# A change to a kernel

A Trainium2 kernel in raw Bass. Each change is traced through the code before it is run; then its result is given, and at the end why.

## The inputs

From the reference program:

~~~python
kernel_name = 'mk_cond_seq_d4_seqx_r4_e9a80c'
~~~

The reference program's inputs, by name, type and shape:

~~~text
x: float32 [4, 512, 288]
cond_1152: float32 [4, 288]
L0_cond_w_adaln: float32 [288, 1728]
L0_cond_b_adaln: float32 [1728]
L0_cond_w_qkv: float32 [288, 864]
L0_cond_b_qkv: float32 [864]
L0_cond_w_proj: float32 [288, 288]
L0_cond_b_proj: float32 [288]
L0_cond_w_gate: float32 [288, 4]
L0_cond_w1: float32 [4, 288, 1152]
L0_cond_b1: float32 [4, 1152]
L0_cond_w2: float32 [4, 1152, 288]
L0_cond_b2: float32 [4, 288]
L1_cond_W_qkv: float32 [288, 864]
L1_cond_b_qkv: float32 [864]
L1_cond_W_proj: float32 [288, 288]
L1_cond_b_proj: float32 [288]
L1_cond_W_fc1: float32 [288, 1152]
L1_cond_b_fc1: float32 [1152]
L1_cond_W_fc2: float32 [1152, 288]
L1_cond_b_fc2: float32 [288]
L1_cond_W_ada: float32 [288, 1728]
L1_cond_b_ada: float32 [1728]
L2_cond_P: float32 [288, 64]
L2_cond_W: float32 [2016, 288]
L2_cond_b: float32 [2016]
L3_cond_ln1_w: float32 [288]
L3_cond_ln1_b: float32 [288]
L3_cond_wq: float32 [288, 288]
L3_cond_wk: float32 [288, 288]
L3_cond_wv: float32 [288, 288]
L3_cond_wo: float32 [288, 288]
L3_cond_wo_b: float32 [288]
L3_cond_ln2_w: float32 [288]
L3_cond_ln2_b: float32 [288]
L3_cond_fc1_w: float32 [288, 1152]
L3_cond_fc1_b: float32 [1152]
L3_cond_fc2_w: float32 [1152, 288]
L3_cond_fc2_b: float32 [288]
L3_cond_ada_w: float32 [288, 1728]
L3_cond_ada_b: float32 [1728]
~~~

## The kernel

This version passes the check below. Parts that the changes do not touch are left out, as marked.

~~~python
from contextlib import ExitStack
import numpy as np
import concourse.bass as bass
from concourse import mybir
ALU = mybir.AluOpType
ACT = mybir.ActivationFunctionType
AX = mybir.AxisListType
F32 = mybir.dt.float32
F32R = mybir.dt.float32r
I32 = mybir.dt.int32
B, N, C = 4, 512, 288
NH = 16
HD = C // NH
HID = 4 * C
NE = 4
RD = 64
P = 128
TT = N // P
KC = 3
CW = C // KC
REP = 4
CR = C - 2 * P
# ... lines 23 to 25 left out
AHEAD = 3
HG = 4
NG = NH // HG
HT = P // HD
QT = -(-2 * NH // HT)
QR = [HD * min(HT, 2 * NH - HT * i) for i in range(QT)]
# ... lines 32 to 36 left out
NL = 3
MOD = 6 * C
COL_LN = QT
# ... lines 40 to 48 stand in the diff
        0: [(0, "B", [("LN1a", 0)]), (0, "C", [("V", 0)]), (1, "A", [("LN1b", 0)]), (1, "B", [("V", 1)]), (1, "C", [("LN1c", 0)]),
            (2, "A", [("V", 2), ("LN1d", 0)]), (2, "B", [("LN1e", 0)]), (2, "C", [("V", 3), ("LN1f", 0)]), (3, "A", [("LN1g", 0)]),
            (3, "B", [("LN1h", 0)])],
        1: [(0, "A", [("T1", 0)]), (0, "B", [("T1", 1)]), (0, "C", [("T1", 2)]), (1, "A", [("P", 0)]), (1, "B", [("P", 1), ("pj", 0)]),
            (1, "C", [("pj", 1)]), (2, "A", [("pj", 2), ("pj", 3)]), (2, "C", [("LN2a", 0)]), (3, "A", [("LN2b", 0)]), (3, "B", [("LN2c", 0)]),
            (3, "C", [("LN2d", 0)])],
        2: [(0, "A", [("LN2e", 0)]), (0, "B", [("LN2f", 0)]), (0, "C", [("LN2g", 0)]), (1, "A", [("LN2h", 0)]), (1, "C", [("T2", 0)]),
            (2, "A", [("T2", 1)]), (2, "C", [("T2", 2)]), (3, "B", [("lg", 0)])],
        3: [(1, "B", [("lt", 0)]), (2, "A", [("top2", 0)])],
    }[g]
    for kt_, p, w in own:
        work.setdefault((kt_, p), []).extend(w)
    out = []
    for kind, arg in work.get((kt, place), []):
        if kind == "P" and g and not nxt:
            continue
        if kind == "R" and g + arg >= NG and not nxt:
            continue
        if kind in ("on", "rb", "ob") and g == 0 and not prev:
            continue
        if kind[:3] in ("T1", "LN1") and not nxt:
# ... lines 70 to 78 stand in the diff
        for kt in range(TT):
            tile(g, kt, (0, 1))
            others(g, kt, "A")
# ... lines 82 to 85 left out
def banks_of_other_work():
    table = {}
    n = 0
# ... lines 89 to 99 stand in the diff
def weights_at(j, first, last):
    return [k for k, at, when in ((0, 6, last), (1, 0, first), (2, 4, first)) if when and j == at]
def wait_alone(eng, sem, value, passed):
    eng.wait_ge(sem, value)
    eng.sem_inc(passed, 1)
def kernel_body(nc, a, out):
# ... lines 106 to 108 left out
    with ExitStack() as ctx:
# ... lines 110 to 114 left out
        def keep(name, shape, dt=F32):
            t, base[0] = put(name, shape, dt, base[0])
            return t
# ... lines 118 to 126 left out
        cols = keep("cols", [P, NL, NCOL])
        modcol = keep("modcol", [P, NL, 4, KC, B])
        ident = keep("ident", [P, P])
        lowmask = keep("lowmask", [P, TT, NE, NE])
        onesr = keep("onesr", [2, CR], F32R)
        wgate = keep("wgate", [P, KC, NE])
        masks = keep("masks", [P, 2])
# ... lines 134 to 150 left out
        selden = keep("selden", [P, HG])
        nmT = keep("nmT", [2 * HG, N], F32R)
        cw = keep("cw", [P, B * TT, NE])
        tk = keep("tk", [P, 4, TT, NE])
        tkm = keep("tkm", [P, 2, TT])
        tkc = keep("tkc", [P, 2, TT, NE, NE])
# ... lines 157 to 168 stand in the diff
        oT, at = put("oT", [P, NG, N], F32, at)
        pT, at = put("pT", [P, 2 * HG, N], F32, at)
        shared = at
# ... lines 172 to 202 left out
        eye8, at = put("eye8", [RD, 2, B, RD], F32, at)
        assert at <= nc.sbuf_usable_end
        ps = ctx.enter_context(nc.psum_tensor("ps", [P, 8, N], F32))
        def bank(i):
            return ps[:, i, :]
        names = """ld_const ld_x ld_cond ld_wf0 ld_wf1 ld_ada0 ld_ada1 ld_skew ld_gate ld_w ld_p silu_done
            skew_mm skew_out skew_stored0 skew_stored1 sk_tr sk_dve ex_mm ex_ev mod_mm mod_cp mod_rep mod_stored mod_tr md_step
            ln1_step ln2_step xn1_ready xn2_ready xc1_ready xc2_ready tr1_done tr2_done h1_ready h2_ready
            h1r_done h1h_done wq_hi wq_ready qk_mm hi_done lo_done qk_st stack_ld0 stack_ld1 stack_ld2 stack_ld3 ones_ld
            v_mm v_ready max_mm mx_done nh_done nm_ready nm_tr nmT_ready nm_ld0 nm_ld1 st_mm exp_done pv_done
            oc_done on_mm rec_done rbc_ready ob_tr oT_ready pj_mm xa_g xa_done
# ... lines 214 to 220 stand in the diff
        @block.sync
        def _(sp):
# ... lines 223 to 229 stand in the diff
                src = a["w_skew"][:, k * 1024:(k + 1) * 1024]
                sp.dma_start(wf[0:CW, k % 2, 0:2, :], src[0:2 * CW].rearrange("(c p) n -> p c n", p=CW)).then_inc(S[f"ld_wf{k % 2}"], 16)
                sp.dma_start(wf[:, k % 2, 2, :], src[2 * CW:C + 1]).then_inc(S[f"ld_wf{k % 2}"], 16)
            def load_ada(l):
                src = a["w_ada"][l]
                sp.dma_start(ada[0:CW, l % 2, 0:2, :], src[0:2 * CW].rearrange("(c p) n -> p c n", p=CW)).then_inc(S[f"ld_ada{l % 2}"], 16)
                sp.dma_start(ada[:, l % 2, 2, :], src[2 * CW:C + 1]).then_inc(S[f"ld_ada{l % 2}"], 16)
# ... lines 237 to 253 left out
            for l in range(NL):
                if l == 2:
                    sp.wait_ge(S["xr_done"], TT * B)
# ... lines 257 to 259 left out
                else:
                    sp.wait_ge(S["fc2_mm"], NJ * B * (NE + l - 1) + 3)
                if l:
                    sp.wait_ge(S["xm_done"], TT * B * (NE + l - 1))
                sp.dma_start(gates[:, :, :], modd[l, :, 2 * C:3 * C].partition_broadcast(P)).then_inc(S["ld_gate"], 16)
                sp.dma_start(ks[4 * HD:4 * HD + 2, :, :].rearrange("r h (t n) -> r (h t) n", n=CR).bitcast(F32),
                             onesr[:, :].bitcast(F32).unsqueeze(1).to_broadcast([2, NH * N // CR, CR])).then_inc(S["ones_ld"], 16)
                def store_tile(i, tile):
# ... lines 268 to 271 left out
                    for part, done in enumerate(("hi_done", "lo_done")):
                        wait_alone(sp, S[done], i * QT + (tile + 1), S["sp_passed"])
                        sp.dma_start(qkd[o:o + QR[tile] // HD, part], qk[0:QR[tile], tile % 2, part, :].bitcast(F32)).then_inc(S["qk_st"], 16)
                    wait_alone(sp, S["qk_st"], i * 32 * QT + 32 * (tile + 1), S["sp_passed"])
                def stack(i, g):
# ... lines 277 to 281 left out
                    for to, row, src in ((qs, 0, qkd[o:o + HG]), (qs, 2, qkd[o:o + HG]), (ks, 0, qkd[o + HG:o + 2 * HG]),
                                         (ks, 2, qkd[o + HG:o + 2 * HG, 1:2]), (ks, 3, qkd[o + HG:o + 2 * HG, 0:1])):
                        src = src.rearrange("h a d n -> (a d) h n")
                        sp.dma_start(to[HD * row:HD * row + src.shape[0], heads, :].bitcast(F32), src).then_inc(S[f"stack_ld{g}"], 16)
                def maxima(G, g):
                    sp.wait_ge(S["nmT_ready"], G + 1)
                    for row in range(2):
                        sp.dma_start(qs[4 * HD + row:4 * HD + row + 1, HG * g:HG * g + HG, :].bitcast(F32),
                                     nmT[HG * row:HG * row + HG, :].bitcast(F32)).then_inc(S[f"nm_ld{g % 2}"], 16)
# ... lines 291 to 330 left out
            with sp.Fori(0, B) as b:
                sp.wait_ge(S["xm_done"], b * TT + (TT * B * (NE + 1) + TT))
                sp.dma_start(out.rearrange("b (t p) c -> p (b t) c", p=P)[:, bass.ds(b * TT, TT), :],
                             xres[:, bass.ds(b * TT, TT), :]).then_inc(S["out_done"], 16)
            sp.wait_ge(S["out_done"], 16 * B)
# ... lines 336 to 404 stand in the diff
            pe.sem_inc(S["tr2_done"], 2 * KC)
            pe.sem_inc(S["pv_done"], 16)
            pe.sem_inc(S["fc2_mm"], 3)
            pe.wait_ge(S["silu_done"], 2)
            for n in range(8):
# ... lines 410 to 412 left out
                    pe.wait_ge(S["skew_out"], n - 3)
                for c in range(KC):
                    k = CW + (c == KC - 1)
# ... lines 416 to 422 stand in the diff
                if l:
                    pe.wait_ge(S["mod_cp"], 4 * l)
                for n in range(4):
                    for c in range(KC):
                        k = CW + (c == KC - 1)
                        ins = mm(ps[0:B, 4 + n, 0:MC], silu[0:k, c, :], ada[0:k, l % 2, c, n * MC:(n + 1) * MC],
# ... lines 429 to 454 left out
            def double(n):
                pe.wait_ge(S["ex_ev"], TAYLOR + n)
                e = (TAYLOR - 1 + n) % 2
# ... lines 458 to 463 stand in the diff
                def bank_free(kind, key, sem, value):
                    n = BANK[kind, key]
                    if n in reads:
                        pe.wait_ge(S[reads[n][0]], reads[n][1])
                    reads[n] = (sem, value)
                    return n
                def qk_tile(i, tile):
                    n = bank_free("P", tile, "lo_done", i * QT + (tile + 1))
# ... lines 472 to 502 left out
                def turn_layernorm(which, c, i):
                    ready, done, read = (("xn1_ready", "tr1_done", "h1r_done"), ("xn2_ready", "tr2_done", "h2_ready"))[which - 1]
# ... lines 505 to 511 left out
                    ins.then_inc(S[done], 1)
# ... lines 513 to 519 left out
                def gate_logits(i, bb):
                    n = bank_free("lg", 0, "lg_cp", i + 1)
                    pe.wait_ge(S["h2_ready"], i * KC + KC)
                    for c in range(KC):
                        ins = mm(ps[0:NE, n, :], wgate[:, c, :], h2T[:, c, bass.ds(bb * N, N)], start=(c == 0), stop=(c == KC - 1))
                    ins.then_inc(S["lg_mm"], 1)
                def turn_logits(i):
                    n = bank_free("lt", 0, "tk_in", i + 1)
                    wait_alone(pe, S["lg_cp"], i + 1, S["pe_passed"])
# ... lines 529 to 534 stand in the diff
                    for i in which:
                        u = NU * g + qt * HG + i
                        v = u - first
# ... lines 538 to 561 left out
                def tiles(g, kt, which):
                    for i in which:
                        score_tiles(g, kt, (i,))
# ... lines 565 to 571 stand in the diff
                            turn_maxima(g + arg)
                        elif kind == "on":
                            row_sums(g + arg)
                        elif kind == "ob":
                            turn_reciprocals(g + arg)
# ... lines 577 to 580 left out
                        elif kind == "pj":
                            projection(arg, it - 1)
                        elif kind == "T2":
                            turn_layernorm(2, arg, it - 1)
                        elif kind == "lg":
# ... lines 586 to 591 stand in the diff
                    elif g or prev:
                        value_products(g - 1, TT - 1)
                def all_read():
                    for sem, value in reads.values():
                        pe.wait_ge(S[sem], value)
                def start():
                    if l == 1:
                        pe.wait_ge(S["evac_done"], TT * B * NE + TT)
                    if l == 2:
                        pe.wait_ge(S["xr_done"], TT * B)
# ... lines 602 to 647 left out
            def fc2(p, first, it, j):
# ... lines 649 to 651 left out
                for t in range(TT):
                    if j == 0:
                        pe.wait_ge(S["evac_done"], it * TT + (t + 1))
                    for n, (g, w) in enumerate(((gh, w2h), (gh, w2l), (gl, w2h))):
# ... lines 656 to 662 stand in the diff
                        fc1(p, first, it, j)
                    if j == 1 and prev:
# ... lines 665 to 673 stand in the diff
                pe.wait_ge(S["u_cp"], 1)
                for b in range(B):
                    ins = mm(ps[0:RD, 4 + b, 0:C], GE[:, b, :], hU[:, :], start=True, stop=True)
                ins.then_inc(S["eu_mm"], 1)
                pe.wait_ge(S["eu_cp"], 1)
            def rotation():
                pe.wait_ge(S["evac_done"], TT * B * (NE + 1) + TT)
                for b in range(B):
                    if b in (0, B - 1):
                        pe.wait_ge(S["xm_done"], TT * (B * NE + b + 1))
                    for c in range(KC):
                        if b:
                            pe.wait_ge(S["xt_cp"], (b - 1) * KC + (c + 1))
                        for t in range(TT):
                            ins = tr(ps[0:CW, c, t * P:(t + 1) * P], xres[:, b * TT + t, c * CW:(c + 1) * CW], ident[:, :])
                        ins.then_inc(S["xt_tr"], 1)
                    if b:
                        pe.wait_ge(S["z_cp"], b)
                    for c in range(KC):
                        pe.wait_ge(S["xt_cp"], b * KC + (c + 1))
                        ins = mm(ps[0:RD, 3, :], U[:, c, :], xT[:, c, :], start=(c == 0), stop=(c == KC - 1))
                    ins.then_inc(S["z_mm"], 1)
                    pe.wait_ge(S["z_cp"], b + 1)
                    for t in range(TT):
                        if b:
                            pe.wait_ge(S["xr_done"], (b - 1) * TT + t + 1)
                        ins = mm(ps[:, 4 + t, 0:C], zT[:, t * P:(t + 1) * P], EUt[:, b, :], start=True, stop=True)
                        ins.then_inc(S["r_mm"], 1)
            for l in range(NL):
# ... lines 703 to 707 left out
                with pe.Fori(1, B - 1) as b:
                    attention_work(l, b, True, True)[1]()
                attention_work(l, B - 1, True, False)[1]()
                attention_work(l, B - 1, True, False)[2]()
                if l == 1:
# ... lines 713 to 721 stand in the diff
            A = nc.scalar.activation
            act.sem_inc(S["exp_done"], 2)
            act.sem_inc(S["oc_done"], 1)
# ... lines 725 to 727 left out
            A(silu[0:CW, :, :], silu[0:CW, :, :], ACT.Silu).then_inc(S["silu_done"], 1)
            for n in range(8):
# ... lines 730 to 732 left out
                A(vsb[:, n % 2, :], ps[0:B, n % 4, :], ACT.Copy).then_inc(S["skew_out"], 1)
                act.wait_ge(S["skew_out"], n + 1)
                act.dma_start(vd[:, n * 512:(n + 1) * 512], vsb[:, n % 2, :]).then_inc(S[f"skew_stored{n % 2}"], 16)
            def qkv_weights_high(l):
                act.wait_ge(S["ld_w"], 48 * (l + 1))
                A(wqh[:, :, :], wqraw[:, 0:2, :], ACT.Copy).then_inc(S["wq_hi"], 1)
                A(wqt[:, :], wqraw[:, 2, :], ACT.Copy).then_inc(S["wq_hi"], 1)
            for l in range(NL):
# ... lines 741 to 745 left out
                for n in range(4):
                    act.wait_ge(S["mod_mm"], 4 * l + n + 1)
                    A(modsb[:, n * (MOD // 4):(n + 1) * (MOD // 4)], ps[0:B, 4 + n, 0:MOD // 4], ACT.Copy).then_inc(S["mod_cp"], 1)
                act.wait_ge(S["mod_cp"], 4 * l + 4)
                A(modx[:, :, :].rearrange("b s (r c) -> b s r c", c=CR), modsb[:, :].rearrange("b (s c) -> b s c", c=C)[:, :, 2 * P:C].unsqueeze(2)
                  .to_broadcast([B, 6, REP, CR]), ACT.Copy).then_inc(S["mod_rep"], 1)
                act.dma_start(modd[l], modsb[:, :]).then_inc(S["mod_stored"], 16)
            def hidden_tile(l, e, it, j):
                act.wait_ge(S["fc1_mm"], it * NJ + (j + 1))
                act.wait_ge(S["gl_done"], it * NJ + (j + 1))
                act.wait_ge(S["fc2_mm"], it * NJ + (j + 1))
# ... lines 757 to 762 stand in the diff
                if NQ * p + k:
                    act.wait_ge(S["w1_ready"], NQ * p + k)
                A(w1h[:, :, o], w1raw[:, 0:2, o], ACT.Copy).then_inc(S["hi_w"], 1)
                A(w1t[:, :], w1raw[:, 2, o], ACT.Copy).then_inc(S["hi_w"], 1)
                A(w2h[:, NJP * k:NJP * (k + 1), :], w2raw[:, NJP * k:NJP * (k + 1), :], ACT.Copy).then_inc(S["hi_w"], 1)
            def attention_work(l, b, prev, nxt):
                G, it = b * NG + B * NG * l, b + B * l
                def high_part(i, tile):
# ... lines 771 to 774 left out
                    A(qk[0:rows, tile % 2, 0, :], ps[0:rows, BANK["P", tile], :], ACT.Identity, bias=cols[0:rows, l, tile:tile + 1]).then_inc(S["hi_done"], 1)
                def maxima_out(g):
# ... lines 777 to 779 left out
                    A(nmT[:, :], ps[0:2 * HG, BANK["R", g % NG], :], ACT.Copy).then_inc(S["nmT_ready"], 1)
                def layernorm_out(which, c, i, bb):
# ... lines 782 to 787 left out
                    A(dst, ps[:, BANK[f"T{which}", c], :], ACT.Identity, bias=modcol[:, l, 2 * which - 2, c, bass.ds(bb, 1)],
                      scale=modcol[:, l, 2 * which - 1, c, bass.ds(bb, 1)]).then_inc(S[("h1r_done", "h2_ready")[which - 1]], 1)
                def split_high(c, i):
                    act.wait_ge(S["h1r_done"], i * KC + (c + 1))
                    A(hTh[:, c, :], hTraw[:, c, :], ACT.Copy).then_inc(S["h1h_done"], 1)
                def spread_reciprocals(g):
                    act.wait_ge(S["rec_done"], G + (g + 1))
                    A(rbc[:, :, :, :], rsm[:, :, :].unsqueeze(3).to_broadcast([P, TT, HG, 32]), ACT.Copy).then_inc(S["rbc_ready"], 1)
                def sums_out(g):
                    act.wait_ge(S["pv_done"], G * TT + (TT * (g + 1) + 16))
                    act.wait_ge(S["oT_ready"], G + (g + 1))
                    A(oc[:, :], bank(4), ACT.Copy).then_inc(S["oc_done"], 1)
                def exps(g, kt, which):
                    if not nxt and g == NG - 1 and kt == TT - 1 and which[0] == 0:
                        weights_high(0 if l == 0 else NE + l - 1, 0)
                    for i in which:
                        act.wait_ge(S["st_mm"], G * NU + (NU * g + kt * HG + i + 1))
                        act.wait_ge(S["pv_done"], G * TT + (TT * g + kt + 15))
                        A(pT[:, kt % 2 * HG + i, :], bank(2 + i % 2), ACT.Exp, scale=SCALE).then_inc(S["exp_done"], 1)
                def logits_out(i):
                    act.wait_ge(S["lg_mm"], i + 1)
                    A(lgT[:, :], ps[0:NE, BANK["lg", 0], :], ACT.Copy).then_inc(S["lg_cp"], 1)
# ... lines 810 to 818 stand in the diff
                        elif kind == "T1":
                            layernorm_out(1, arg, it + 1, b + 1)
                            split_high(arg, it + 1)
                        elif kind == "rb":
                            spread_reciprocals(g + arg)
# ... lines 824 to 852 left out
            def mlp(l, e, p, b, first, last, done=0):
                it = b + B * p
                for j in range(NJ):
                    for k in weights_at(j, first, last):
# ... lines 857 to 862 stand in the diff
                        for c in range(KC):
                            act.wait_ge(S["xt_tr"], b * KC + c + 1)
                            if b:
                                act.wait_ge(S["z_mm"], b)
                            A(xT[:, c, :], ps[0:CW, c, :], ACT.Copy).then_inc(S["xt_cp"], 1)
                        act.wait_ge(S["z_mm"], b + 1)
                        if b:
                            act.wait_ge(S["r_mm"], b * TT)
                        A(zT[:, :], ps[0:RD, 3, :], ACT.Copy).then_inc(S["z_cp"], 1)
# ... lines 872 to 881 left out
                if l == 1:
                    act.wait_ge(S["u_tr"], 1)
                    A(hU[:, :], ps[0:RD, 3, 0:C], ACT.Copy).then_inc(S["u_cp"], 1)
                    act.wait_ge(S["eu_mm"], 1)
                    A(EUt[:, :, :], ps[0:RD, 4:8, 0:C], ACT.Copy).then_inc(S["eu_cp"], 1)
# ... lines 887 to 896 left out
        def _(dve):
            V = nc.vector
            dve.sem_inc(S["evac_done"], TT)
            dve.sem_inc(S["oT_ready"], 1)
# ... lines 901 to 907 stand in the diff
                def step(ins, wait=True):
                    k[0] += 1
                    ins.then_inc(ln, 1)
                    if wait:
                        wait_alone(dve, ln, i * LN_STEPS + k[0], S["dve_passed"])
                var, y, u, w = (nwt[:, n, :] for n in range(4))
                for part in parts:
# ... lines 915 to 931 left out
                    if part in "gh":
                        for t in (0, 1) if part == "g" else (2, 3):
                            V.tensor_scalar(xn[:, t, 0:C], xrow(b, t), mv[:, t, 0:1], y[:, t:t + 1],
                                            ALU.subtract, ALU.mult).then_inc(S[f"xn{which}_ready"], 1)
                    if part == "h":
                        dve.wait_ge(S[f"xn{which}_ready"], i * TT + TT)
                        V.tensor_copy(xn[:, :, C:KC * P].rearrange("p t (r c) -> p t r c", c=CR),
                                      xn[:, :, 2 * P:C].unsqueeze(2).to_broadcast([P, TT, REP - 1, CR])).then_inc(S[f"xc{which}_ready"], 1)
# ... lines 940 to 943 left out
            for l in range(NL):
                dve.wait_ge(S["mod_tr"], l + 1)
                tp = ps[:, 0, 0:4 * KC * B].rearrange("p (s c b) -> p s c b", s=4, c=KC)
                for s in (0, 2):
                    for c in range(KC):
                        lnw = cols[:, l, COL_LN + 3 * s + c:COL_LN + 3 * s + c + 1]
                        lnb = cols[:, l, COL_LN + 3 * s + KC + c:COL_LN + 3 * s + KC + c + 1]
                        V.tensor_scalar(modcol[:, l, s + 1, c, :], tp[:, s + 1, c, :], 1.0, lnw, ALU.add, ALU.mult).then_inc(S["md_step"], 1)
                        V.tensor_scalar(stats[:, 0, 0:B], tp[:, s + 1, c, :], 1.0, lnb, ALU.add, ALU.mult).then_inc(S["md_step"], 1)
                        k = (l * 2 + s // 2) * KC + c
                        dve.wait_ge(S["md_step"], 3 * k + 2)
                        V.tensor_tensor(modcol[:, l, s, c, :], stats[:, 0, 0:B], tp[:, s, c, :], ALU.add).then_inc(S["md_step"], 1)
                        dve.wait_ge(S["md_step"], 3 * k + 3)
            def qkv_weights_low(l):
                dve.wait_ge(S["wq_hi"], 2 * (l + 1))
                V.tensor_tensor(wql[:, 0:2, :], wqraw[:, 0:2, :], wqh[:, :, :].bitcast(F32), ALU.subtract)
                V.scalar_tensor_tensor(out=wql[:, 2, :], in0=wqt[:, :].bitcast(F32), scalar=masks[:, 1:2], in1=wqraw[:, 2, :],
                                       op0=ALU.mult, op1=ALU.add).then_inc(S["wq_ready"], 1)
# ... lines 962 to 964 left out
            V.tensor_tensor(skew[:, :, :], skew[:, :, :], vt, ALU.subtract).then_inc(S["sk_dve"], 1)
            dve.wait_ge(S["sk_dve"], 1)
            for h in range(2):
                V.tensor_scalar(sx[:, h, :, :], skew[:, :, :], (1 - 2 * h) * 2.0 ** -DOUBLINGS, None, ALU.mult).then_inc(S["sk_dve"], 1)
# ... lines 969 to 971 left out
            V.scalar_tensor_tensor(out=flat(ey[:, 0]), in0=flat(sx[:, :, :, :]), scalar=1.0 / TAYLOR, in1=flat(eye8[:, :, :, :]),
                                   op0=ALU.mult, op1=ALU.add).then_inc(S["ex_ev"], 1)
# ... lines 974 to 996 left out
            def split_input(i, b):
                if not (isinstance(i, int) and i == 0):
                    dve.wait_ge(S["fc1_mm"], i * NJ)
                for c in range(KC):
                    V.tensor_copy(hh[:, c, :], h2T[:, c, bass.ds(b * N, N)]).then_inc(S["hh_done"], 1)
                for c in range(KC):
                    dve.wait_ge(S["hh_done"], i * KC + (c + 1))
                    src = h2T[:, c, bass.ds(b * N, N)]
                    if c < 2:
                        V.tensor_tensor(hl[:, c, :], src, hh[:, c, :].bitcast(F32), ALU.subtract).then_inc(S["hs_done"], 1)
                    else:
                        V.scalar_tensor_tensor(out=hl[:, c, :], in0=hh[:, c, :].bitcast(F32), scalar=masks[:, 0:1], in1=src,
                                               op0=ALU.mult, op1=ALU.add).then_inc(S["hs_done"], 1)
            def weights_low(p, k):
# ... lines 1011 to 1014 left out
                V.scalar_tensor_tensor(out=w1l[:, 2, o], in0=w1t[:, :].bitcast(F32), scalar=masks[:, 1:2], in1=w1raw[:, 2, o],
                                       op0=ALU.mult, op1=ALU.add).then_inc(S["w1_ready"], 1)
                dve.wait_ge(S["hi_w"], n + 3)
                V.tensor_tensor(w2l[:, q, :], w2raw[:, q, :], w2h[:, q, :].bitcast(F32), ALU.subtract).then_inc(S["w2_ready"], 1)
            def attention_work(l, b, prev, nxt):
                G, it = b * NG + B * NG * l, b + B * l
                def low_part(i, tile):
                    dve.wait_ge(S["hi_done"], i * QT + (tile + 1))
                    rows, slot = QR[tile], tile % 2
                    V.scalar_tensor_tensor(out=qk[0:rows, slot, 1, :], in0=ps[0:rows, BANK["P", tile], :], scalar=cols[0:rows, l, tile:tile + 1],
                                           in1=qk[0:rows, slot, 0, :].bitcast(F32), op0=ALU.add, op1=ALU.subtract).then_inc(S["lo_done"], 1)
                def split_h1(i, c):
                    dve.wait_ge(S["h1h_done"], i * KC + (c + 1))
                    if c < 2:
                        V.tensor_tensor(hTl[:, c, :], hTraw[:, c, :], hTh[:, c, :].bitcast(F32), ALU.subtract).then_inc(S["h1_ready"], 1)
                    else:
                        V.scalar_tensor_tensor(out=hTl[:, c, :], in0=hTh[:, c, :].bitcast(F32), scalar=masks[:, 0:1], in1=hTraw[:, c, :],
                                               op0=ALU.mult, op1=ALU.add).then_inc(S["h1_ready"], 1)
                def maxima(g, qt, which, first):
                    for i in which:
                        dve.wait_ge(S["max_mm"], G * NU + (NU * g + qt * HG + i + 1))
                        V.tensor_reduce(mx[:, g % NG, qt, i:i + 1], bank(MAX_BANKS[(NU * g + qt * HG + i - first) % 3]), AX.X, ALU.max).then_inc(S["mx_done"], 1)
                def negate(g):
                    dve.wait_ge(S["mx_done"], G * NU + NU * (g + 1))
                    V.tensor_scalar(nm[:, g % NG, :, 0:HG], mx[:, g % NG, :, :], -1.0, None, ALU.mult).then_inc(S["nh_done"], 1)
                    dve.wait_ge(S["nh_done"], G + (g + 1))
                    V.scalar_tensor_tensor(out=nm[:, g % NG, :, HG:2 * HG], in0=mx[:, g % NG, :, :], scalar=-1.0,
                                           in1=nm[:, g % NG, :, 0:HG].bitcast(F32), op0=ALU.mult, op1=ALU.subtract).then_inc(S["nm_ready"], 1)
                def v_out(t):
                    dve.wait_ge(S["v_mm"], it * TT + (t + 1))
                    dve.wait_ge(S["pv_done"], it * 16 + 16)
                    V.tensor_tensor(vaug[:, t, :, 0:HD], ps[:, BANK["V", t], 0:C].rearrange("p (h d) -> p h d", h=NH),
                                    vbias[:, :].rearrange("p (h d) -> p h d", h=NH), ALU.add).then_inc(S["v_ready"], 1)
                def reciprocals(g):
                    dve.wait_ge(S["on_mm"], G + (g + 1))
                    V.reciprocal(rsm[:, :, :].rearrange("p t h -> p (t h)"), ps[:, BANK["on", g % NG], 0:NU]).then_inc(S["rec_done"], 1)
                def normalise(g):
                    dve.wait_ge(S["ob_tr"], G + (g + 1))
                    V.tensor_tensor(oT[:, g % NG, :], ps[:, BANK["ob", g % NG], :], oc[:, :], ALU.mult).then_inc(S["oT_ready"], 1)
                def residual(t, i, bb):
                    dve.wait_ge(S["pj_mm"], i * TT + (t + 1))
                    V.tensor_tensor(tmpx[:, :], ps[:, BANK["pj", t], 0:C], gate_row(bb), ALU.mult).then_inc(S["xa_g"], 1)
                    dve.wait_ge(S["xa_g"], i * TT + (t + 1))
                    V.tensor_tensor(xrow(bb, t), xrow(bb, t), tmpx[:, :], ALU.add).then_inc(S["xa_done"], 1)
                    dve.wait_ge(S["xa_done"], i * TT + (t + 1))
                def tiles(g, kt, which):
                    if not nxt and g == NG - 1 and kt == TT - 1 and which[0] == 0:
                        weights_low(0 if l == 0 else NE + l - 1, 0)
                    if g + 2 < NG or nxt:
                        maxima(g + 2, kt, which, 2 * NU)
# ... lines 1065 to 1071 stand in the diff
                            split_h1(it + 1, arg)
                        elif kind == "on":
                            reciprocals(g + arg)
                        elif kind == "ob":
                            normalise(g + arg)
# ... lines 1077 to 1119 left out
            def top2(b, lt_bank):
                k = [0]
                def step(ins, wait=True):
                    k[0] += 1
                    ins.then_inc(S["tk_step"], 1)
                    if wait:
                        dve.wait_ge(S["tk_step"], b * 9 + k[0])
                dve.wait_ge(S["lg_tr"], b + 1)
                lg, e1, rank, sel = (tk[:, i, :, :] for i in range(4))
# ... lines 1129 to 1131 left out
                V.tensor_tensor(e1, lg, tkm[:, 0, :].unsqueeze(2).to_broadcast([P, TT, NE]), ALU.subtract).then_inc(S["tk_in"], 1)
# ... lines 1133 to 1164 left out
            def mlp(l, e, p, b, prev, next_batch, first, last, ahead=False, done=0):
                it = b + B * p
                for j in range(NJ):
                    for k in weights_at(j, first, last):
                        weights_low(p + (k == 0), k)
                    if j == NJ - 1 and next_batch is not None:
                        split_input(it + 1, next_batch)
                    if ahead and j < 8:
                        if j == 0:
                            dve.wait_ge(S["xm_done"], TT * B * (NE - 1) + TT)
                        layernorm(1, B * (l + 1), 0, EPS[l + 1], "abcdefgh"[j])
                    if j >= done:
                        hidden_low(it, j)
                    if prev is not None:
                        if j == 1:
                            bias_out(prev[0], it - 1)
                        if 2 <= j < 2 + TT:
                            add_mlp(l, prev[1], it - 1, prev[2], j - 2)
# ... lines 1183 to 1188 left out
                            V.tensor_tensor(xres[:, b * TT + t, :], xres[:, b * TT + t, :], ps[:, 4 + t, 0:C], ALU.add).then_inc(S["xr_done"], 1)
# ... lines 1190 to 1216 left out
def kernel(**inputs):
# ... lines 1218 to 1244 left out
    cols = np.zeros((P, NL, NCOL), f)
# ... lines 1246 to 1252 left out
    iu, ju = np.triu_indices(RD, k=1)
    w_skew = np.zeros((C + 1, RD * RD), f)
    w_skew[:C, iu * RD + ju] = x["L2_cond_W"].T
    w_skew[C, iu * RD + ju] = x["L2_cond_b"]
    low = np.zeros((P, TT, NE, NE), f)
# ... lines 1258 to 1263 stand in the diff
    eye8[np.arange(RD), :, :, np.arange(RD)] = 1
    arrays = {
        "x": x["x"], "condT": x["cond_1152"].T, "w_gate": chunks(x["L0_cond_w_gate"], 1),
        "w_ada": np.stack([np.concatenate([w, b[None]], 0) for w, b in zip(ada_w, ada_b)]),
        "w_skew": w_skew, "P": x["L2_cond_P"], "cols": cols,
        "wqkv": np.stack([chunks(by_group(w), REP) for w in qkv_w]), "wproj": np.stack([split_heads(w, b) for w, b in zip(proj_w, proj_b)]),
        "vbias": np.stack([qb[2 * C:] for qb in qkv_b]),
# ... lines 1271 to 1277 stand in the diff
    aps = {k: nc.dram_tensor(f"in_{k}", v.shape, mybir.dt.from_np(v.dtype), kind="ExternalInput").ap() for k, v in arrays.items()}
    out = nc.dram_tensor("out", (B, N, C), F32, kind="ExternalOutput").ap()
    kernel_body(nc, aps, out)
    r = run_bass_kernel_spmd(nc, [{f"in_{k}": v for k, v in arrays.items()}], core_ids=[0])
    return r.results[0]["out"]
~~~

## The check

Each version is built for the chip and then run in the instruction-level simulator with its race detector on. The run must end, and the outputs must be finite and agree with the reference within bounds. A version can fail by a data race, a semaphore race, a deadlock, NaN or inf, wrong values, a read of memory that it has not written, or a refusal by the build. The simulator fills memory that was never written with NaN and refuses most reads of bytes that still belong to an earlier tile.

## Change 1, to the kernel above

~~~diff
--- before.py
+++ after.py
@@ -40,9 +40,12 @@
 COL_FC = COL_LN + 4 * KC
 NCOL = COL_FC + NE * NJ
 LN_STEPS = 20
-HH_START, HH_FWD, HH_BWD = 4, 27, 7
+FWD_KT = (0, 2)
+FWD_J = (2, 6)
+FWD_AT = B * NG * len(FWD_KT)
+assert FWD_AT + NE * B * len(FWD_J) == RD and B * NG * TT == RD
 RSQRT_MAGIC = 0x5F3759DF
-def other_work(g, kt, place, prev, nxt, moe):
+def other_work(g, kt, place, prev, nxt, l):
     work = {(kt_, p): list(w) for kt_, p, w in (
         (0, "A", [("P", (4, None, 2, 3)[g])] if g != 1 else []), (1, "A", [("R", 1)]), (1, "C", [("on", -1)]), (2, "A", [("rb", -1)]), (2, "B", [("ob", -1)]))}
     own = {
@@ -70,9 +73,11 @@
             continue
         if kind[:3] in ("pj", "T2", "LN2", "lg", "lt", "top") and not prev:
             continue
-        if kind in ("lg", "lt", "top2") and not moe:
+        if kind in ("lg", "lt", "top2") and l:
             continue
         out.append((kind, arg))
+    if place == "B" and (l == 0 and kt in FWD_KT or l == 1):
+        out.append(("HH", g * TT + kt if l else g * len(FWD_KT) + FWD_KT.index(kt)))
     return out
 def walk(tile, others, pv):
     for g in range(NG):
@@ -89,11 +94,15 @@
     for g in range(NG):
         for kt in range(TT):
             for place in "ABC":
-                for kind, arg in other_work(g, kt, place, True, True, True):
-                    if kind[:2] in ("LN", "to", "rb"):
+                for kind, arg in other_work(g, kt, place, True, True, 0):
+                    if kind[:2] in ("LN", "to", "rb", "HH"):
                         continue
                     table[kind, (g + arg) % NG if kind in ("R", "on", "ob") else arg] = 6 + n % 2
                     n += 1
+                for l in range(2):
+                    for kind, arg in other_work(g, kt, place, True, True, l):
+                        if kind == "HH":
+                            table["HH%d" % l, arg] = 6 + (n - 1) % 2
     return table
 BANK = banks_of_other_work()
 MAX_BANKS = (0, 1, 5)
@@ -157,12 +166,16 @@
         U = keep("U", [CW, KC, RD])
         GE = keep("GE", [RD, B, RD])
         hA = keep("hA", [CW, KC, RD])
-        hV = keep("hV", [CW, KC, RD])
         hp = keep("hp", [CW, KC, RD])
-        hr = keep("hr", [CW, 2 * RD])
         hR = keep("hR", [CW, 2 * RD])
+        hu = keep("hu", [CW, RD])
+        hvc = keep("hvc", [CW, KC])
         hC = keep("hC", [CW, RD])
-        hs = keep("hs", [CW, 16])
+        hS = keep("hS", [CW, RD])
+        hs = keep("hs", [CW, 8])
+        hmask = keep("hmask", [CW, KC, RD])
+        hv = keep("hv", [CW, 2, KC])
+        he = keep("he", [CW, 2])
         region = base[0]
         qs, at = put("qs", [P, NH, N], F32R, region)
         ks, at = put("ks", [P, NH, N], F32R, at)
@@ -214,7 +227,7 @@
             lg_mm lg_cp lg_tr tk_step tk_in tk_exp tk_r cw_ready
             ld_wp0 ld_wp1 ld_wp2 ld_b2 hi_w w1_ready w2_ready hh_done hs_done
             fc1_mm gf_done gh_done gl_done fc2_mm evac_done gm_done xm_done
-            hh_step u_tr u_cp eu_mm eu_cp xc_done xt_tr xt_cp z_mm z_cp r_mm xr_done
+            hh_init hh_step hh_ready hh_mm hh_cp hh_up u_tr u_cp eu_mm eu_cp xc_done xt_tr xt_cp z_mm z_cp r_mm xr_done
             out_done setup_done sp_passed pool_passed dve_passed pe_passed""".split()
         S = {n: ctx.enter_context(nc.semaphore(n)) for n in names}
         block = ctx.enter_context(nc.Block())
@@ -223,7 +236,7 @@
             for dst, src in ((ident[:, :], a["ident"]), (cols[:, :, :], a["cols"]),
                              (lowmask[:, :, :, :], a["lowmask"]),
                              (wgate[:, :, :], a["w_gate"].rearrange("c p e -> p c e")), (masks[:, :], a["masks"]),
-                             (onesr[:, :].bitcast(F32), a["ones"]), (selden[:, :], a["selden"]), (eye8[:, :, :, :], a["eye8"])):
+                             (onesr[:, :].bitcast(F32), a["ones"]), (selden[:, :], a["selden"]), (eye8[:, :, :, :], a["eye8"]), (hmask[:, :, :], a["hmask"])):
                 sp.dma_start(dst, src).then_inc(S["ld_const"], 16)
             sp.dma_start(silu[0:CW, :, :], a["condT"].rearrange("(c p) b -> p c b", p=CW)).then_inc(S["ld_cond"], 16)
             def load_wf(k):
@@ -336,69 +349,57 @@
         @block.gpsimd
         def _(pool):
             g = nc.gpsimd
-            RED = bass.bass_isa.ReduceOp.add
             pool.dma_start(hA[:, :, :], a["P"].rearrange("(c p) d -> p c d", p=CW)).then_inc(S["ld_p"], 16)
-            pool.wait_ge(S["ld_const"], 16 * 8)
-            g.memset(hs[:, :], 0.5).then_inc(S["hh_step"], 1)
-            g.memset(U[:, :, :], 0.0).then_inc(S["hh_step"], 1)
-            pool.wait_ge(S["hh_step"], 2)
-            g.tensor_copy(U[0:RD, 0, :], ident[0:RD, 0:RD]).then_inc(S["hh_step"], 1)
-            g.memset(hs[:, 1:2], -1.0).then_inc(S["hh_step"], 1)
-            pool.wait_ge(S["hh_step"], HH_START)
+            pool.wait_ge(S["ld_const"], 16 * 9)
+            half, neg, nrm, sg, den = (hs[:, i:i + 1] for i in range(5))
+            g.memset(half, 0.5).then_inc(S["hh_init"], 1)
+            g.memset(neg, -1.0).then_inc(S["hh_init"], 1)
+            g.memset(U[:, :, :], 0.0).then_inc(S["hh_init"], 1)
+            pool.wait_ge(S["hh_init"], 3)
+            g.tensor_copy(U[0:RD, 0, :], ident[0:RD, 0:RD]).then_inc(S["hh_init"], 1)
+            pool.wait_ge(S["hh_init"], 4)
             pool.wait_ge(S["ld_p"], 16)
-            half, neg, sig, nrm, al, sg, sn, den, c, idj, keepj = (hs[:, i:i + 1] for i in range(11))
-            wide = [CW, KC, RD]
-            with pool.Fori(0, RD) as j:
-                n = [0]
-                def step(ins):
-                    n[0] += 1
-                    ins.then_inc(S["hh_step"], 1)
-                    wait_alone(pool, S["hh_step"], j * HH_FWD + (HH_START + n[0]), S["pool_passed"])
-                vj = hV[:, :, bass.ds(j, 1)]
-                step(g.tensor_copy(vj, hA[:, :, bass.ds(j, 1)]))
-                step(g.tensor_copy(idj, ident[0:CW, bass.ds(j, 1)]))
-                step(g.tensor_tensor(hp[:, :, :], hA[:, :, :], vj.to_broadcast(wide), ALU.mult))
-                step(g.tensor_tensor(hp[:, 0, :], hp[:, 0, :], hp[:, 1, :], ALU.add))
-                step(g.tensor_tensor(hr[:, 0:RD], hp[:, 0, :], hp[:, 2, :], ALU.add))
-                step(g.tensor_scalar(hr[:, RD:2 * RD], hA[:, 0, :], idj, 1.0, ALU.mult, ALU.mult))
-                step(g.partition_all_reduce(hR[:, :], hr[:, :], CW, RED))
-                step(g.tensor_copy(sig, hR[:, bass.ds(j, 1)]))
-                step(g.tensor_copy(al, hR[:, bass.ds(j + RD, 1)]))
+            n = [0]
+            def step(ins):
+                n[0] += 1
+                ins.then_inc(S["hh_step"], 1)
+                pool.wait_ge(S["hh_step"], n[0])
+            def outer(row, w):
+                step(g.tensor_tensor(hp[:, :, 0:w], row.unsqueeze(1).to_broadcast([CW, KC, w]),
+                                     hvc[:, :].unsqueeze(2).to_broadcast([CW, KC, w]), ALU.mult))
+                return hp[:, :, 0:w]
+            step(g.tensor_copy(he[:, 0:1], ident[0:CW, 0:1]))
+            for j in range(RD):
+                v, c, sn = hv[:, j % 2, :], hC[:, j:j + 1], hS[:, j:j + 1]
+                g.tensor_tensor(v, hA[:, :, j], hmask[:, :, j], ALU.mult).then_inc(S["hh_ready"], 1)
+                step(g.tensor_copy(he[:, (j + 1) % 2:(j + 1) % 2 + 1], ident[0:CW, j + 1:j + 2]))
+                pool.wait_ge(S["hh_cp"], j + 1)
+                sig, al = hR[:, j:j + 1], hR[:, RD + j:RD + j + 1]
                 step(g.tensor_tensor(nrm, sig, half, ALU.pow))
                 step(g.tensor_scalar(sg, al, 0.0, 2.0, ALU.is_ge, ALU.mult))
-                step(g.tensor_scalar(sg, sg, 1.0, -1.0, ALU.mult, ALU.add))
-                step(g.tensor_tensor(sn, nrm, sg, ALU.mult))
-                step(g.tensor_tensor(den, al, sn, ALU.mult))
-                step(g.tensor_tensor(den, den, sig, ALU.add))
+                step(g.tensor_scalar(sn, sg, nrm, nrm, ALU.mult, ALU.subtract))
+                step(g.tensor_scalar(den, al, sn, sig, ALU.mult, ALU.add))
                 step(g.tensor_scalar(den, den, 1e-37, 1e38, ALU.max, ALU.min))
                 step(g.tensor_tensor(c, den, neg, ALU.pow))
-                step(g.tensor_copy(hC[:, bass.ds(j, 1)], c))
-                step(g.tensor_tensor(sig, idj, sn, ALU.mult))
-                step(g.tensor_tensor(hV[:, 0, bass.ds(j, 1)], hV[:, 0, bass.ds(j, 1)], sig, ALU.add))
-                step(g.tensor_scalar(hr[:, 0:RD], hR[:, RD:2 * RD], sn, 1.0, ALU.mult, ALU.mult))
-                step(g.tensor_tensor(hr[:, 0:RD], hr[:, 0:RD], hR[:, 0:RD], ALU.add))
-                step(g.tensor_scalar(hr[:, 0:RD], hr[:, 0:RD], c, 1.0, ALU.mult, ALU.mult))
-                step(g.tensor_tensor(hp[:, :, :], hr[:, 0:RD].unsqueeze(1).to_broadcast(wide), vj.to_broadcast(wide), ALU.mult))
-                step(g.tensor_tensor(hA[:, :, :], hA[:, :, :], hp[:, :, :], ALU.subtract))
-                step(g.tensor_scalar(keepj, idj, -1.0, 1.0, ALU.mult, ALU.add))
-                step(g.tensor_scalar(hA[:, 0, :], hA[:, 0, :], keepj, 1.0, ALU.mult, ALU.mult))
-                assert n[0] == HH_FWD, n
-            with pool.Fori(0, RD) as i:
-                j = (RD - 1) - i
-                n = [0]
-                def step(ins):
-                    n[0] += 1
-                    ins.then_inc(S["hh_step"], 1)
-                    wait_alone(pool, S["hh_step"], i * HH_BWD + (HH_START + RD * HH_FWD + n[0]), S["pool_passed"])
-                vj = hV[:, :, bass.ds(j, 1)]
-                step(g.tensor_tensor(hp[:, :, :], U[:, :, :], vj.to_broadcast(wide), ALU.mult))
-                step(g.tensor_tensor(hp[:, 0, :], hp[:, 0, :], hp[:, 1, :], ALU.add))
-                step(g.tensor_tensor(hr[:, 0:RD], hp[:, 0, :], hp[:, 2, :], ALU.add))
-                step(g.partition_all_reduce(hR[:, 0:RD], hr[:, 0:RD], CW, RED))
-                step(g.tensor_tensor(hr[:, 0:RD], hR[:, 0:RD], hC[:, bass.ds(j, 1)].to_broadcast([CW, RD]), ALU.mult))
-                step(g.tensor_tensor(hp[:, :, :], hr[:, 0:RD].unsqueeze(1).to_broadcast(wide), vj.to_broadcast(wide), ALU.mult))
-                step(g.tensor_tensor(U[:, :, :], U[:, :, :], hp[:, :, :], ALU.subtract))
-                assert n[0] == HH_BWD, n
+                if j + 1 < RD:
+                    row, rest = hu[:, j + 1:RD], hA[:, :, j + 1:RD]
+                    step(g.tensor_scalar(hvc[:, :], v, c, 1.0, ALU.mult, ALU.mult))
+                    step(g.tensor_scalar(row, hR[:, RD + j + 1:2 * RD], sn, 1.0, ALU.mult, ALU.mult))
+                    step(g.tensor_tensor(row, row, hR[:, j + 1:RD], ALU.add))
+                    step(g.tensor_tensor(rest, rest, outer(row, RD - 1 - j), ALU.subtract))
+            top = hA[0:RD, 0, :]
+            step(g.tensor_tensor(top, top, hmask[0:RD, 0, :], ALU.mult))
+            step(g.tensor_tensor(hp[0:RD, 0, :], hS[0:RD, :], ident[0:RD, 0:RD], ALU.mult))
+            step(g.tensor_tensor(top, top, hp[0:RD, 0, :], ALU.add))
+            for j in reversed(range(RD)):
+                v = hv[:, (j + 1) % 2, :]
+                g.tensor_copy(v, hA[:, :, j]).then_inc(S["hh_ready"], 1)
+                pool.wait_ge(S["hh_ready"], 2 * RD - j)
+                step(g.tensor_scalar(hvc[:, :], v, hC[:, j:j + 1], 1.0, ALU.mult, ALU.mult))
+                pool.wait_ge(S["hh_cp"], 2 * RD - j)
+                rest = U[:, :, j:RD]
+                g.tensor_tensor(rest, rest, outer(hR[:, j:RD], RD - j), ALU.subtract).then_inc(S["hh_up"], 1)
+                pool.wait_ge(S["hh_up"], RD - j)
         @block.tensor
         def _(pe):
             mm, tr = nc.tensor.matmul, nc.tensor.transpose
@@ -416,7 +417,7 @@
                     ins = mm(ps[0:B, n % 4, :], silu[0:k, c, :], wf[0:k, (n // 2) % 2, c, (n % 2) * 512:(n % 2) * 512 + 512],
                              start=(c == 0), stop=(c == KC - 1))
                 ins.then_inc(S["skew_mm"], 1)
-            pe.wait_ge(S["ld_const"], 16 * 8)
+            pe.wait_ge(S["ld_const"], 16 * 9)
             MC = MOD // 4
             for l in range(NL):
                 pe.wait_ge(S[f"ld_ada{l % 2}"], 32 * (l // 2 + 1))
@@ -458,6 +459,14 @@
                 pair_products(2 + e, ey[:, e], ey[:, e])
             def products(c, wh, wl, h_high, h_low):
                 return ((wh, h_high), (wh, h_low), (wl, h_high)) if c < 2 else ((wl, h_low),)
+            def householder(n, back, slot):
+                to = ps[0:CW, n, :]
+                wide = [CW, CW]
+                for c in range(KC):
+                    ins = mm(to[:, 0:RD], hv[:, slot, c:c + 1].to_broadcast(wide), (U if back else hA)[:, c, :], start=(c == 0), stop=(c == KC - 1))
+                if not back:
+                    ins = mm(to[:, RD:2 * RD], he[:, slot:slot + 1].to_broadcast(wide), hA[:, 0, :], start=True, stop=True)
+                ins.then_inc(S["hh_mm"], 1)
             def attention_work(l, b, prev, nxt):
                 G, it = b * NG + B * NG * l, b + B * l
                 reads = {}
@@ -529,6 +538,14 @@
                     for t in range(TT):
                         ins = tr(ps[:, n, t * NE:(t + 1) * NE], lgT[:, t * P:(t + 1) * P], ident[0:NE, 0:NE])
                     ins.then_inc(S["lg_tr"], 1)
+                def reflect(s):
+                    done = b * (FWD_AT // B) + s if l == 0 else b * (RD // B) + (RD + s)
+                    n = bank_free(f"HH{l}", s, "hh_cp", done + 1)
+                    if l == 0:
+                        wait_alone(pe, S["hh_ready"], done + 1, S["pe_passed"])
+                    else:
+                        wait_alone(pe, S["hh_ready"], done + 1, S["pe_passed"])
+                    householder(n, l, s % 2)
                 def max_tiles(g, qt, which, first):
                     if qt == 0 and which[0] == 0:
                         pe.wait_ge(S[f"stack_ld{g % NG}"], G * 20 + (80 * (g // NG) + 80))
@@ -565,7 +582,7 @@
                         if g + 2 < NG or nxt:
                             max_tiles(g + 2, kt, (i,), 2 * NU)
                 def others(g, kt, place):
-                    for kind, arg in other_work(g, kt, place, prev, nxt, l == 0):
+                    for kind, arg in other_work(g, kt, place, prev, nxt, l):
                         if kind == "P":
                             qk_tile(it + (g > 0), arg)
                         elif kind == "R":
@@ -586,6 +603,8 @@
                             gate_logits(it - 1, b - 1)
                         elif kind == "lt":
                             turn_logits(it - 1)
+                        elif kind == "HH":
+                            reflect(arg)
                 def pv(g, kt):
                     if kt:
                         value_products(g, kt - 1)
@@ -656,7 +675,7 @@
                         ins = mm(ps[:, 4 + t, 0:C], g[:, j % 3, t * P:(t + 1) * P], w[:, j, :], start=(j == 0 and n == 0),
                                  stop=(j == NJ - 1 and n == 2))
                 ins.then_inc(S["fc2_mm"], 1)
-            def mlp(p, b, first, prev, done=0):
+            def mlp(p, b, first, prev, done, moe):
                 it = b + B * p
                 for j in range(NJ):
                     if j >= done:
@@ -665,9 +684,13 @@
                         fc2(p - first, False, it - 1, NJ - 1)
                     if j >= 2:
                         fc2(p, first, it, j - 2)
+                    if moe and j in FWD_J:
+                        s = it * len(FWD_J) + (FWD_AT + FWD_J.index(j))
+                        wait_alone(pe, S["hh_ready"], s + 1, S["pe_passed"])
+                        householder(3, False, FWD_J.index(j))
                 fc2(p, first, it, NJ - 2)
             def rotation_matrices():
-                pe.wait_ge(S["hh_step"], HH_START + RD * (HH_FWD + HH_BWD))
+                pe.wait_ge(S["hh_up"], RD)
                 for c in range(KC):
                     ins = tr(ps[0:RD, 3, c * CW:(c + 1) * CW], U[:, c, :], ident[0:CW, 0:CW])
                 ins.then_inc(S["u_tr"], 1)
@@ -713,9 +736,9 @@
                     rotation_matrices()
                 for e in range(NE if l == 0 else 1):
                     p = e if l == 0 else NE + l - 1
-                    mlp(p, 0, True, e > 0, 0 if e else AHEAD)
+                    mlp(p, 0, True, e > 0, 0 if e else AHEAD, l == 0)
                     with pe.Fori(1, B) as b:
-                        mlp(p, b, False, True)
+                        mlp(p, b, False, True, 0, l == 0)
                 fc2(p, False, B * p + B - 1, NJ - 1)
         @block.scalar
         def _(act):
@@ -757,6 +780,9 @@
                 gelu, bias = ACT.Gelu if l == 2 else ACT.Gelu_apprx_tanh, cols[:, l, COL_FC + NJ * e + j:COL_FC + NJ * e + j + 1]
                 A(gf[:, j % 3, :], bank(j % 3), gelu, bias=bias).then_inc(S["gf_done"], 1)
                 A(gh[:, j % 3, :], bank(j % 3), gelu, bias=bias).then_inc(S["gh_done"], 1)
+            def products_out(n, done, cols=2 * RD):
+                act.wait_ge(S["hh_mm"], done + 1)
+                A(hR[:, 0:cols], ps[0:CW, n, 0:cols], ACT.Copy).then_inc(S["hh_cp"], 1)
             def weights_high(p, k):
                 act.wait_ge(S[f"ld_wp{k}"], 32 * (p + 1))
                 o = slice(NJP * P * k, NJP * P * (k + 1))
@@ -810,9 +836,14 @@
                 def top2_exp(i):
                     act.wait_ge(S["tk_in"], i + 1)
                     A(tk[:, 1, :, :], tk[:, 1, :, :], ACT.Exp).then_inc(S["tk_exp"], 1)
+                def reflect_out(s):
+                    done = b * (FWD_AT // B) + s if l == 0 else b * (RD // B) + (RD + s)
+                    products_out(BANK[f"HH{l}", s], done, (2 - l) * RD)
                 def others(g, kt, place):
-                    for kind, arg in other_work(g, kt, place, prev, nxt, l == 0):
-                        if kind == "P":
+                    for kind, arg in other_work(g, kt, place, prev, nxt, l):
+                        if kind == "HH":
+                            reflect_out(arg)
+                        elif kind == "P":
                             high_part(it + (g > 0), arg)
                         elif kind == "R":
                             maxima_out(g + arg)
@@ -857,6 +888,8 @@
                         weights_high(p + (k == 0), k)
                     if j >= done:
                         hidden_tile(l, e, it, j)
+                    if l == 0 and j in FWD_J:
+                        products_out(3, it * len(FWD_J) + (FWD_AT + FWD_J.index(j)))
             for l in range(NL):
                 if l == 2:
                     for b in range(B):
@@ -901,7 +934,7 @@
             dve.sem_inc(S["gl_done"], 3)
             V.memset(silu[CW:CW + 1, :, :], 1.0).then_inc(S["silu_done"], 1)
             V.memset(vaug[:, :, :, :], 1.0)
-            dve.wait_ge(S["ld_const"], 16 * 8)
+            dve.wait_ge(S["ld_const"], 16 * 9)
             def layernorm(which, i, b, eps, parts, xn_free=None):
                 ln = S[f"ln{which}_step"]
                 k = [{"a": 0, "b": 2, "c": TT, "d": TT + 7, "e": TT + 10, "f": TT + 13, "g": LN_STEPS, "h": LN_STEPS}[parts[0]]]
@@ -1065,7 +1098,7 @@
                         if kt == TT - 1 and which[-1] == HG - 1:
                             negate(g + 2)
                 def others(g, kt, place):
-                    for kind, arg in other_work(g, kt, place, prev, nxt, l == 0):
+                    for kind, arg in other_work(g, kt, place, prev, nxt, l):
                         if kind == "P":
                             low_part(it + (g > 0), arg)
                         elif kind == "T1":
@@ -1258,6 +1291,8 @@
     low[:, :] = np.tril(np.ones((NE, NE), f), -1)
     selden = np.zeros((P, HG), f)
     selden[32 * np.arange(HG) + HD, np.arange(HG)] = 1
+    hmask = np.ones((CW, KC, RD), f)
+    hmask[:RD, 0] = np.tril(hmask[:RD, 0])
     masks = np.zeros((P, 2), f)
     masks[32:64, 0] = masks[96:, 0] = masks[64:, 1] = -1
     eye8 = np.zeros((RD, 2, B, RD), f)
@@ -1271,7 +1306,7 @@
         "w1": np.stack([chunks(w, REP) for w in (*x["L0_cond_w1"], x["L1_cond_W_fc1"], x["L3_cond_fc1_w"])]),
         "w2": np.concatenate([x["L0_cond_w2"], x["L1_cond_W_fc2"][None], x["L3_cond_fc2_w"][None]]),
         "b2": np.concatenate([x["L0_cond_b2"], x["L1_cond_b_fc2"][None], x["L3_cond_fc2_b"][None]]),
-        "ident": np.eye(P, dtype=f), "lowmask": low, "ones": np.ones((2, CR), f), "eye8": eye8, "selden": selden, "masks": masks,
+        "ident": np.eye(P, dtype=f), "lowmask": low, "ones": np.ones((2, CR), f), "eye8": eye8, "selden": selden, "masks": masks, "hmask": hmask,
     }
     arrays = {k: np.ascontiguousarray(v) for k, v in arrays.items()}
     nc = bacc.Bacc("TRN2", target_bir_lowering=False, num_devices=1)
~~~

### Trace

1. The diff, hunk by hunk.
 - Constants: `HH_*` go; `FWD_KT=(0,2)`, `FWD_J=(2,6)`, `FWD_AT` come. `other_work` takes `l` and appends "HH" at place B.
 - `banks_of_other_work`: keys ("HH0", s) and ("HH1", s) in banks 6/7.
 - SBUF: `hV`, `hr` go; `hu hvc hS hmask hv he` come; `hs` shrinks.
 - Semaphores `hh_init hh_ready hh_mm hh_cp hh_up` added.
 - Ninth constant DMA, `hmask`; three waits become 16*9.
 - Pool: both loops are unrolled, and `partition_all_reduce` is gone.
 - PE: `householder`, `reflect`, bank 3 in the MoE mlp, and `rotation_matrices` waits `hh_up`.
 - ACT: `products_out`, `reflect_out`. DVE: the argument only. Host: `hmask`.

2. Counts. B=4, NG=4: `FWD_AT` = 32, and 4*4*2 = 32 more gives RD = 64. B*NG*TT = 64. Both asserts hold. In layer 0, `done = b*8 + s` with s = 2g + index: b=0 gives 0..7, b=3 gives 24..31. In mlp, s = 2*it+32+index: it=0 gives 32, 33; it=7 gives 46, 47; it=15 gives 62, 63. In layer 1, `done = 16b + 64 + s`: 64..127. The 128 products match `hh_ready`: forward j makes it j+1, backward j makes it 128-j.

3. Slots. Forward Pool writes `hv[:, j % 2, :]`; PE uses s%2 with 8b even, and `FWD_J.index(j)` = 0/1 for even/odd s. Backward Pool uses (j+1)%2; product i has j = 63-i, so (64-i)%2 = i%2, while PE uses s%2 with 16b even. j=63 uses slot 0, j=0 slot 1. They match.

4. Can PE read `he`, `hv` or `hA` too early or see them overwritten? `he` slot 0 is written by a waited step before j=0. Iteration j writes slot (j+1)%2, last read by product j-1, whose copy was awaited by `hh_cp` ≥ j in iteration j-1. `hv` slot j%2 was last read by product j-2. `hA` rest is updated only after `hh_cp` ≥ j+1 and waited through `hh_step` before the next `hh_ready`. The `v` write has no own wait in the forward loop, but Pool reads `v` only after `hh_cp` ≥ j+1, which follows PE's wait on `hh_ready` ≥ j+1. Closed.

5. `hR`: ACT writes it for j+1 after `hh_mm`, hence after `hh_ready` j+2, which is issued after the steps reading `hR[:, j + 1:RD]` and `sig`, `al` were waited. At j=63 the last reader is `den`, also waited. Backward, `outer(hR[:, j:RD], ...)` is a Python argument, so its step is emitted and waited before the subtract. `U` is then waited through `hh_up` = 64-j before the next `hh_ready`. Each `hh_step` wait follows its own single increment, so no other increment can satisfy it. Pool-to-Pool dependences all carry waits, which the GPSIMD page of the Trainium skill asks for only across cores.

6. Arithmetic. Is leaving sn out of `v` a fault? The true vector is w = v + sn·e. Product columns 0..63 give v·A, columns 64..127 give row j through `he`. sig = v·v because v is masked to rows ≥ j; al = A[j,j]. `sn = sg*nrm - nrm` is ±nrm. den = al*sn + sig = w·w/2. row = sn*A[j] + v·A = w·A. The update uses c*v rather than c*w, so only row j of `rest` is wrong. Later v have `hmask` zero at row j (tril keeps p ≥ column), so it is never used; `top * hmask` removes it before the backward pass. The diagonal gets `hS*ident`. Rows in chunks 1 and 2 have mask 1. Backward columns below j are untouched, because identity columns below j have no entries in rows ≥ j. `min(1e38)`/`max(1e-37)` stay. Closed.

7. j edges. j=63 reads `ident[0:CW, 64:65]`, in range. `if j + 1 < RD` skips width 0; j=62 has width 1. `hS`, `hC` columns are all written before use. `hvc` is written before every outer. `hp[:, :, 0:w]` is written before being read. `hu[:, j+1:RD]` is written, waited, added.

8. PE operands. Stationary `[96,1].to_broadcast([96,96])` is F32, moving F32 `[96,64]`, output `[96,64]` in one bank. The broadcast is a step of 0 in the free dimension, with partitions still from dim 0. The second `start=True` in the bank clears bits over the zero region as the PSUM page says, but the first group is already complete and data is not cleared. Layer 1 writes 64 columns and ACT copies `(2 - l) * RD` = 64; layer 0 copies 128. No unwritten column is read.

9. Banks 6/7. HH takes 6+(n-1)%2, the bank of the newest item. g0 kt0 B: n ≥ 1 because ("P",4) stands at A, so HH0 0 shares P's bank. `bank_free` waits the recorded reader (`lo_done`) and records `hh_cp`, done+1. Middle: g1 kt1 B in layer 1 follows pj 0 in its bank; its DVE read comes from `residual`, which needs only `pj_mm`. Last: g3 kt3 B, layer 1: lg is filtered out by `l`, the key still exists from the l=0 numbering. g3 kt1 B likewise uses lt's number with no lt running; whatever used the bank last is in `reads`. In layer 0 the kt are 0 and 2, so HH never stands right behind lt, whose reader `top2` comes at (2,A). Across calls `all_read` waits every recorded entry; its call sites are left out.

10. Bank 3 in mlp. fc1 uses j%3, fc2 uses 4..7. Before e=0 b=0 j=2 the last exp readers of bank 3 were awaited for the value products; those lines are left out, but the product consumes `pT`. Between mlp products `hh_ready` ≥ s+1 implies Pool saw `hh_cp` ≥ s. After product 63 (it=15, j=6), can layer 1's score tile hit bank 3 while ACT reads it? ACT's copy precedes gelu j=7 onward on a queue the Trainium skill's TensorE page calls strict FIFO, and fc2 for those j needs their output; `start` in layer 1 also waits `evac_done`. Closed.

11. Deadlock? At j=2 PE issues fc1(2), fc2(0), then waits `hh_ready`. Pool needs only `hh_cp` of the previous product. ACT does hidden_tile(2), then waits `hh_mm`. hidden_tile(2) needs `fc2_mm` ≥ it*NJ+3, met with the initial 3, so no need of PE past the householder. hidden_tile(6) needs fc2 up to 3 of this batch, issued at j=5. fc2(0) needs `evac_done`, made by DVE at j=1. At b=0 e=0 `done`=3 skips tiles 0..2 but not `products_out`. In attention, ACT stops at HH before its next exps; PE reaches HH without needing those exps, having only earlier readers to await. DVE has no "HH" branch and skips it. No cycle is visible.

12. Constants and waits. The list now has nine DMAs; Pool, PE and DVE wait 144. Whether ACT has its own such wait stands in lines left out. `hmask` is `[96,3,64]` on both sides and covered by Pool's 144. `rotation_matrices` waits `hh_up` ≥ 64 after layer 1's attention, when all 128 products have been issued. No printed use of `hV`, `hr` or `HH_START` remains. `hs` indices 0..4 fit 8. The SBUF change is about +12 bytes unpadded; the total cannot be formed.

13. Two pointer scalars in `tensor_scalar(sn, sg, nrm, nrm, ...)` and `(den, al, sn, sig, ...)` are both F32. The Trainium skill's same-dtype rule is stated for VectorE; these meet it, and for Pool it does not say.

14. Weighing: the handshake, slot parity, bank sharing and algebra all close. The riskiest new access is ACT's rewrite of the single `hR` against Pool's reads; it is closed by the waited steps before the next `hh_ready`. What remains is the left-out tail: it must not call `others` again. The forecast is a pass.

Verdict before the run: it passes the check (chance of passing: 80 in 100).

### Result

The version passed the check.

## Why change 1 passed

A near version deadlocked:

~~~text
DeadlockException: Deadlock detected!
simulate(): machine quiescent with 19 timeline(s) still parked — deadlock:
  core 0 I-13933: parked on SemWait { wait: SyncWait { sync_type: semaphore, id: 199, ant_name: Some("hh_mm"), wait_mode: sem_ge_reg, wait_value: None, wait_reg: Some("Activation_tmp_13930") }, receive_overhead_ns: 8 }
  core 0 I-1436: parked on SemWait { wait: SyncWait { sync_type: semaphore, id: 200, ant_name: Some("hh_cp"), wait_mode: sem_ge_imm, wait_value: Some(15), wait_reg: None }, receive_overhead_ns: 35 }
[cut]
~~~

From that version to this one:

~~~diff
--- before.py
+++ after.py
@@ -41,5 +41,5 @@
 NCOL = COL_FC + NE * NJ
 LN_STEPS = 20
-FWD_KT = (1, 3)
+FWD_KT = (0, 2)
 FWD_J = (2, 6)
 FWD_AT = B * NG * len(FWD_KT)
~~~

The tightest place is `bank_free` in `reflect`. An HH product shares the bank of the newest counted item, so PE first waits for that item's reader. PE can only afford this if the reader stands no later in the walk of the engine that performs it.

With `FWD_KT = (0, 2)`, g=3 puts HH at (2, "B"), behind `ob`. `ob` has the parity of `lt`, so PE needs `tk_in` and `oT_ready`. DVE reaches `top2` at (2, "A") and `normalise` at (2, "B") without any later PE tile.

With (1, 3), HH at g=3, kt=1 stands at (1, "B") right behind `("lt", 0)`, whose recorded reader is `tk_in`. `top2` comes only at (2, "A"). DVE likely parks first in `reciprocals` on `on_mm` for the row sums that PE issues after place B; the message prints neither the PE nor the DVE wait.

The count fits. `lt` needs `prev`, so it first runs at b=1, where done = 1*8 + 6 = 14. Pool is parked on `hh_cp` with value 15, and ACT on `hh_mm`, likely for the same 15.

The deciding rule comes from the code: `reads` makes PE wait for a reader that must not depend on PE's later work.

The trace in hindsight. The forecast was right. Step 9 decided it with "HH never stands right behind lt, whose reader `top2` comes at (2,A)", the very condition the near version breaks.

Step 9 is false in "g3 kt3 B, layer 1: lg is filtered out": `lg` belongs to g=2. That product takes the bank of `ob`, the last counted item.

Step 11 is false in "met with the initial 3": that covers only it=0. Later batches also need it*NJ increments, the last issued at j == 1, so the conclusion stands.

Steps 10, 11 and 12 leaned on left-out lines for pT's readers, DVE's other branches and ACT's constant wait. The pass settles these doubts for the simulator; the chip was not run.

To carry over. When work is slotted into a fixed schedule and reuses a bank through a recorded reader, find where that reader's engine performs the read and check that it needs nothing the waiting engine issues later.
